# Selective state-space layer and dequantised feed-forward, pipelined over sequence chunks

A Trainium2 kernel in raw Bass, and a series of changes to it. Each change is traced through the code, then its result is given.

The sequence of 4096 rows is cut into 16 chunks of 256, and each chunk takes eight steps, one per pair of 128-channel tiles; S numbers the steps as `c * PAIRS + j`. In a scan step eight groups of four states run: ACT computes `dA`, Pool forms `dbx`, `dve` scans into the PSUM tensor `hps` (one 2 KiB bank per half) and multiplies into `hc`, Pool adds the halves into `half`, and PE accumulates them in `ysum`. Around these groups the engines interleave the input projection of the next chunk, the output projection of the previous chunk and the feed-forward of the one before that, with `g0`, `g1` and the idle half of `ysum` as shared PSUM banks. Every engine runs its own instruction stream, and only semaphores order them. Each compute semaphore starts at 1, so `after(n)` is reached by n increments, and `bank_uses` turns the planned bank jobs into counts for the release semaphores.

## The inputs

The reference program's inputs, by name, type and shape:

~~~text
L0_attn_hidden_states: float32 [1, 4096, 1024]
L0_attn_in_proj_w: float32 [1024, 4096]
L0_attn_conv_w: float32 [2048, 4]
L0_attn_conv_b: float32 [2048]
L0_attn_x_proj_w: float32 [96, 2048]
L0_attn_dt_proj_w: float32 [2048, 64]
L0_attn_dt_bias: float32 [2048]
L0_attn_A_log: float32 [2048, 16]
L0_attn_D_param: float32 [2048]
L0_attn_out_proj_w: float32 [1024, 2048]
L0_attn_dt_ln_w: float32 [64]
L0_attn_B_ln_w: float32 [16]
L0_attn_C_ln_w: float32 [16]
L0_ffn_q_scales: float32 [1024, 32]
L0_ffn_q_vals: int32 [1024, 32, 32]
L0_ffn_bias: float32 [1024]
~~~

## The kernel

This version passes the check below. Parts that the changes do not touch are left out, as marked.

~~~python
from contextlib import ExitStack
import concourse.bass as bass
from concourse import mybir
ALU = mybir.AluOpType
ACT = mybir.ActivationFunctionType
AX = mybir.AxisListType
F32 = mybir.dt.float32
I32 = mybir.dt.int32
ds = bass.ds
P = 128
L, H, DIN, N, R, KC = 4096, 1024, 2048, 16, 64, 4
QB = 32
G0, G1, SPARE = range(3)
T = 256
NC = L // T
TT = T // P
KH = H // P
PAIRS = DIN // (2 * P)
TILES = DIN // P
E = R + 2 * N
NQ = 4
GW = NQ * T
HALF = GW // 2
EPS_LN = 1e-5
EPS_RMS = 1e-6
ZERO_POINT = 128.0
# ... lines 27 to 36 left out
    def x_job(self, last):
        return self.looped or 0 <= self.c + (2 if last else 1) < NC
    def next_scan(self, last):
        return self.inproj if last else self.scan
# ... lines 41 to 58 left out
    def steps(self):
        return range(PAIRS - 1 if self.c == -2 else 0, PAIRS)
def after(n):
    return max(n, 0) + 1 if isinstance(n, int) else n + 1
def landed(n):
    return 16 * after(n)
LOOP = range(2, NC - 2)
def bank_uses(st, c, bank, j, job=None):
    def uses(i):
        one = Stages(i)
        return sum(len(one.jobs(bank, k)) for k in one.steps())
    kind = j if isinstance(j, int) else 1
    total = (0 if bank == G1 else 2) + sum(uses(i) for i in range(-2, c if isinstance(c, int) else LOOP[0]))
    if not isinstance(c, int):
        total = total + uses(LOOP[0]) * (c - LOOP[0])
    if isinstance(j, int):
        total = total + sum(len(st.jobs(bank, k)) for k in st.steps() if k < j)
    else:
        total = total + len(st.jobs(bank, 0)) + len(st.jobs(bank, 1)) * (j - 1)
    return total if job is None else total + st.jobs(bank, kind).index(job)
# ... lines 79 to 86 left out
def steps(eng, c, step):
    if isinstance(c, int) and c == -2:
        step(PAIRS - 1)
        return
    step(0)
    with eng.Fori(1, PAIRS - 2) as j:
        step(j)
    step(PAIRS - 2)
    step(PAIRS - 1)
def build_program(nc, x, win, wout, wf_codes, wf_scales, ffn_bias, xproj, dtw_in, convw_in, convb_in,
                  dtb_in, alog_in, dparam_in, lnw_in, out):
    ctx = ExitStack()
    with ctx:
        def sb(name, shape, dt=F32):
            return ctx.enter_context(nc.sbuf_tensor(name, shape, dt))
        def pb(name, shape):
            return ctx.enter_context(nc.psum_tensor(name, shape, F32))
        sems = []
        def sem(name):
            sems.append(ctx.enter_context(nc.semaphore(name)))
            return sems[-1]
        dma_sems = []
        def dsem(name):
            dma_sems.append(ctx.enter_context(nc.semaphore(name)))
            return dma_sems[-1]
        xc_dram = nc.dram_tensor("xc_scratch", (NC * PAIRS, P, 2 * T), F32, kind="Internal").ap()
        wf_dram = nc.dram_tensor("wf_scratch", (KH, P, KH * P), F32, kind="Internal").ap()
        bc_dram = nc.dram_tensor("bc_scratch", (NC, 2 * N, T), F32, kind="Internal").ap()
# ... lines 115 to 202 left out
            def _(sp):
                for s in sems:
                    sp.sem_inc(s, 1)
                for s in dma_sems:
                    sp.sem_inc(s, 16)
# ... lines 208 to 215 left out
        def _(sp):
# ... lines 217 to 224 left out
            def iteration(st, c):
# ... lines 226 to 231 left out
                def step(j):
                    S = c * PAIRS + j
# ... lines 234 to 263 left out
                    def next_f():
                        if nx.ffn:
                            sp.wait_ge(wf_st, landed(KH))
                            sp.wait_ge(f_mm, after(S - 2 * PAIRS + 1))
                            sp.dma_start(wf[:].rearrange("p a b -> p (a b)"), wf_dram[jn]).then_inc(wf_in, 16)
# ... lines 269 to 308 left out
        def _(pool):
            nc.gpsimd.memset(ident[:], 0.0).then_inc(id_zero, 1)
            nc.gpsimd.memset(eps_ln[:], EPS_LN).then_inc(zeroed, 1)
            nc.gpsimd.memset(eps_rms[:], EPS_RMS).then_inc(zeroed, 1)
            nc.gpsimd.memset(hstate[:], 0.0).then_inc(zeroed, 1)
            nc.gpsimd.memset(xhist[:], 0.0).then_inc(zeroed, 1)
            nc.gpsimd.memset(ssm[:], 0.0).then_inc(zeroed, 1)
            pool.wait_ge(id_zero, after(1))
            nc.gpsimd.affine_select(out=ident[:], in_=ident[:], compare_op=ALU.not_equal, fill=1.0, base=0,
                                    pattern=[[-1, P]], channel_multiplier=1).then_inc(id_ready, 1)
            def group_of_b(S, k, chunk):
                a, q = divmod(k, NQ)
                pool.wait_ge(scans, after(16 * S + 2 * (k - 1)))
                pool.wait_ge(bb_in[q], landed(chunk + 1))
                if k == 0:
                    pool.wait_ge(dtx_ready, after(S + 1))
                nc.gpsimd.tensor_tensor(
                    dbx[:, k % 2, :].rearrange("p (n t) -> p n t", n=NQ),
                    dtx[:, a * T:(a + 1) * T].unsqueeze(1).to_broadcast([P, NQ, T]),
                    bb[:, NQ * q:NQ * (q + 1), :], ALU.mult).then_inc(dbxs, 1)
            def group_sum(S, k):
                pool.wait_ge(hcs, after(16 * S + 2 * k + 2))
                pool.wait_ge(sum_mm, after(8 * S + k - 3))
                nc.gpsimd.tensor_tensor(half[:, k % 4, :], hc[:, k % 2, 0:HALF], hc[:, k % 2, HALF:GW],
                                        ALU.add).then_inc(halves, 1)
            def iteration(st, c):
                def step(j):
                    S = c * PAIRS + j
                    first, pre, last = (isinstance(j, int) and j == n for n in (0, PAIRS - 2, PAIRS - 1))
                    zz = st.next_scan(last)
                    def add_bias(tt):
                        if first and st.ffn:
                            pool.wait_ge(l2_ready, after(c - 1))
                            pool.wait_ge(consts_in, landed(8))
                            rows = x2[:, st.parity, tt * H:(tt + 1) * H]
                            nc.gpsimd.tensor_tensor(rows, rows, biasb[:], ALU.add).then_inc(bias_add, 1)
                    if st.scan:
                        for k in range(1, 7):
                            group_of_b(S, k, c)
                            group_sum(S, k - 1)
                            if k >= 5:
                                add_bias(k - 5)
                        group_of_b(S, 7, c)
                    elif st.ffn:
                        add_bias(0)
                        add_bias(1)
                    if zz:
                        pool.wait_ge(dt_ready, after(S + 2))
                        pool.wait_ge(xc_in, landed(S + 2))
                        pool.wait_ge(dbxs, after(8 * (S + 1)))
                        nc.gpsimd.tensor_tensor(dtx[:], dt[:, (j + 1) % 2, :], xcs[:, (j + 1) % 2, :],
                                                ALU.mult).then_inc(dtx_ready, 1)
                        group_of_b(S + 1, 0, c + 1 if last else c)
                    if st.scan:
                        group_sum(S, 6)
                        group_sum(S, 7)
                if st.scan:
                    steps(pool, c, step)
                elif st.inproj:
                    step(PAIRS - 1)
                elif st.ffn:
                    step(0)
            iterations(pool, iteration)
        @block.tensor
        def _(pe):
            def transposes(src, tt, i, g, done):
                for m in range(4):
                    kk = 4 * (i % 2) + m
                    mm = nc.tensor.transpose(g[:, m * P:(m + 1) * P], src[:, tt, kk * P:(kk + 1) * P], ident[:])
                mm.then_inc(done, 1)
            pe.wait_ge(id_ready, after(1))
            pe.wait_ge(l1_ready, after(1))
# ... lines 381 to 384 left out
            def iteration(st, c):
                def step(j):
                    S = c * PAIRS + j
                    first, pre, last = (isinstance(j, int) and j == n for n in (0, PAIRS - 2, PAIRS - 1))
                    zz = st.next_scan(last)
                    def earlier(bank, job):
                        return after(bank_uses(st, c, bank, j, job))
                    spare = ysum[:, ds((j + 1) % 2 * 2 * T, 2 * T)]
                    scanned = Stages(c - 1).scan if first and isinstance(c, int) else st.scan
                    def group_sum(SG, j_sum, k):
                        a, q = divmod(k, NQ)
                        pe.wait_ge(halves, after(8 * SG + k + 1))
                        for i in range(2):
                            mm = nc.tensor.matmul(ysum[:, ds(j_sum % 2 * 2 * T + a * T, T)], ident[:],
                                                  half[:, k % 4, i * T:(i + 1) * T],
                                                  start=(q == 0 and i == 0), stop=(q == NQ - 1 and i == 1))
                        mm.then_inc(sum_mm, 1)
                    def group(k):
                        if not st.scan:
                            return
                        if k == 0:
                            pe.wait_ge(spare_free, earlier(SPARE, None))
                            pe.wait_ge(y_ready, after(S - 1))
                        group_sum(S, j, k)
                    def in_proj(w, parity, done):
                        for a in range(2):
                            for kk in range(KH):
                                mm = nc.tensor.matmul(g0[:, a * T:(a + 1) * T], w[:, kk, a * P:(a + 1) * P],
                                                      xnT[:, parity, kk, :], start=(kk == 0), stop=(kk == KH - 1))
                        mm.then_inc(done, 1)
                    def dt_proj():
                        pe.wait_ge(dtw_in_s, landed(S + 2))
                        pe.wait_ge(ss_evac, after(c + 2 if last else c + 1))
                        pe.wait_ge(y_dve, after(S))
                        pe.wait_ge(spare_free, earlier(SPARE, "dt"))
                        for a in range(2):
                            mm = nc.tensor.matmul(spare[:, a * T:(a + 1) * T], dtw[:, a * P:(a + 1) * P],
                                                  ssmT[0:R, :], start=True, stop=True)
                        mm.then_inc(dt_mm, 1)
                    def out_proj(part):
                        if not st.outproj:
                            return
                        if part == 0:
                            pe.wait_ge(wo_in, landed(S - PAIRS + 1))
                            pe.wait_ge(y_ready, after(c * PAIRS - 1))
                            pe.wait_ge(g1_free, earlier(G1, "o"))
                        if part == 3:
                            pe.wait_ge(y_ready, after(c * PAIRS))
                        for kt in range(part * TILES // 4, (part + 1) * TILES // 4):
                            mm = nc.tensor.matmul(g1[:, 0:T], wo[:, kt, :],
                                                  ybuf[:, (1 - st.parity) * PAIRS + kt // 2,
                                                       (kt % 2) * T:(kt % 2 + 1) * T],
                                                  start=(kt == 0), stop=(kt == TILES - 1))
                        if part == 3:
                            mm.then_inc(o_mm, 1)
                    def ffn(tt):
                        if not st.ffn:
                            return
                        if tt == 0:
                            pe.wait_ge(wf_in, landed(S - 2 * PAIRS + 1))
                            pe.wait_ge(l2_evac, after(4 * (c - 1)))
                            pe.wait_ge(g1_free, earlier(G1, "f"))
                        for kk in range(KH):
                            mm = nc.tensor.matmul(g1[:, tt * P:(tt + 1) * P], x2nT[:, kk, tt * P:(tt + 1) * P],
                                                  wf[:, kk, :], start=(kk == 0), stop=(kk == KH - 1))
                        if tt == TT - 1:
                            mm.then_inc(f_mm, 1)
                    def norm2(i):
                        if not (first and st.ffn):
                            return
                        if i == 0:
                            pe.wait_ge(l2_ready, after(c - 1))
                            pe.wait_ge(y_dve, after(min(S, NC * PAIRS) if isinstance(S, int) else S))
                        pe.wait_ge((spare_free, g0_free)[i % 2], earlier((SPARE, G0)[i % 2], f"l2t{i}"))
                        transposes(xrow, i // 2, i, (spare, g0)[i % 2], l2_tr)
                    def norm1(i):
                        if not (pre and st.norm1):
                            return
                        if i == 0:
                            pe.wait_ge(l1_ready, after(c + 3))
                            pe.wait_ge(y_dve, after(S))
                        pe.wait_ge((spare_free, g0_free)[i % 2], earlier((SPARE, G0)[i % 2], f"l1t{i}"))
                        transposes(xrow, i // 2, i, (spare, g0)[i % 2], l1_tr)
                    if st.x_job(last):
                        pe.wait_ge(wx_in, landed(S + PAIRS + 2))
                        pe.wait_ge(l1_evac, after(4 * (c + 3 if last else c + 2)))
                        pe.wait_ge(g0_free, earlier(G0, "x"))
                        in_proj(wx, st.parity if last else 1 - st.parity, x_mm)
                    if scanned and not (first and isinstance(c, int) and c == 0):
                        group_sum(S - 1, j + 1, 6)
                        group_sum(S - 1, j + 1, 7)
                    if st.inproj:
                        pe.wait_ge(g1_free, earlier(G1, "xp"))
                        pe.wait_ge(xc_ready, after(S + PAIRS + 1))
                        for tt in range(TT):
                            for a in range(2):
                                mm = nc.tensor.matmul(g1[:, tt * E:(tt + 1) * E],
                                                      xcn[:, a * T + tt * P:a * T + (tt + 1) * P],
                                                      xprojw[:, 2 * j + a, :], start=(a == 0), stop=(a == 1))
                        mm.then_inc(xp_mm, 1)
                    group(0)
                    out_proj(0)
                    out_proj(1)
                    group(1)
                    if zz and not first and not last:
                        dt_proj()
                    norm2(0)
                    out_proj(2)
                    norm2(1)
                    if last and st.inproj:
                        pe.wait_ge(rms_ready, after(c + 2))
                        pe.wait_ge(g0_free, earlier(G0, "nt"))
                        for tt in range(TT):
                            mm = nc.tensor.transpose(g0[0:E, tt * P:(tt + 1) * P], ssn[:, tt, :], ident[:])
                        mm.then_inc(ss_tr, 1)
                    out_proj(3)
                    norm2(2)
                    group(2)
                    norm2(3)
                    if zz and last:
                        dt_proj()
                    if zz:
                        pe.wait_ge(wz_in, landed(S + 2))
                        pe.wait_ge(g0_free, earlier(G0, "z"))
                        in_proj(wz, 1 - st.parity if last else st.parity, z_mm)
                    group(3)
                    if zz and first:
                        dt_proj()
                    if st.outproj:
                        pe.wait_ge(o_evac, after(S - PAIRS + 1))
                        pe.wait_ge(g1_free, earlier(G1, "ot"))
                        for tt in range(TT):
                            mm = nc.tensor.transpose(g1[:, tt * P:(tt + 1) * P], ostage[:, tt * P:(tt + 1) * P],
                                                     ident[:])
                        mm.then_inc(o_tr, 1)
                    group(4)
                    ffn(0)
                    group(5)
                    norm1(0)
                    ffn(1)
                    norm1(1)
                    norm1(2)
                    norm1(3)
                steps(pe, c, step)
            iterations(pe, iteration)
        @block.scalar
        def _(act):
# ... lines 532 to 534 left out
            act.wait_ge(zeroed, after(5))
            def rstd(mv, r, stats, ln, ready, n):
                act.wait_ge(stats, after(n))
                nc.scalar.activation(r[:], mv[:, :, 1], ACT.Ln, bias=eps_ln[:]).then_inc(ln, 1)
                act.wait_ge(ln, after(n))
                nc.scalar.activation(r[:], r[:], ACT.Exp, scale=-0.5).then_inc(ready, 1)
# ... lines 541 to 550 left out
            def iteration(st, c):
                def step(j):
                    S = c * PAIRS + j
                    first, pre, last = (isinstance(j, int) and j == n for n in (0, PAIRS - 2, PAIRS - 1))
                    SX = S + PAIRS + 1
                    SN = S + 1
                    zz = st.next_scan(last)
                    jn = 0 if last else j + 1
                    def group(k):
                        if not st.scan:
                            return
                        a, q = divmod(k, NQ)
                        if k == 0:
                            act.wait_ge(dt_ready, after(S + 1))
                            act.wait_ge(a_ready, after(1))
                        for b in range(2):
                            act.wait_ge(scans, after(16 * S + 2 * k + b - 1))
                            for i in range(2):
                                n = NQ * q + 2 * b + i
                                at = (2 * b + i) * T
                                ins = nc.scalar.activation(dA[:, at:at + T], dt[:, j % 2, a * T:(a + 1) * T], ACT.Exp,
                                                           scale=a_neg[:, ds((2 * j + a) * N + n, 1)])
                            ins.then_inc(exps, 1)
                    def x_taps():
                        act.wait_ge(x_mm, after(SX + 1))
                        act.wait_ge(conv, after(6 * SX))
                        nc.scalar.copy(xpre[:, :, 0:KC - 1], xhist[:, ds(2 * jn, 2), :]).then_inc(hist_read, 1)
                        act.wait_ge(hist_read, after(SX + 1))
                        g = g0[:].rearrange("p (a t) -> p a t", a=2)
                        nc.scalar.copy(xpre[:, :, KC - 1:], g)
                        nc.scalar.copy(xhist[:, ds(2 * jn, 2), :], g[:, :, T - KC + 1:T]).then_inc(x_evac, 1)
                        act.wait_ge(x_evac, after(SX + 1))
                        act.sem_inc(g0_free, 1)
                        act.wait_ge(xp_mm, after(SX))
                        act.wait_ge(xc_st, landed(SX))
                        for a in range(2):
                            ins = nc.scalar.activation(xcn[:, a * T:(a + 1) * T], xpre[:, a, 0:T], ACT.Identity,
                                                       bias=convb[:, ds(2 * jn + a, 1)],
                                                       scale=convw[:, ds((2 * jn + a) * KC, 1)])
                        ins.then_inc(tap0, 1)
                    def x_sigmoid():
                        act.wait_ge(conv, after(6 * SX + 6))
                        act.wait_ge(xc_ready, after(SX))
                        nc.scalar.activation(ux[:], xcn[:], ACT.Abs).then_inc(ux_act, 1)
                        act.wait_ge(ux_act, after(3 * SX + 1))
                        nc.scalar.activation(ux[:], ux[:], ACT.Exp, scale=-1.0).then_inc(ux_act, 1)
                        act.wait_ge(ux_act, after(3 * SX + 2))
                        nc.scalar.activation(ux[:], ux[:], ACT.Ln, bias=1.0).then_inc(ux_act, 1)
# ... lines 599 to 616 left out
                    def z_out():
                        act.wait_ge(z_mm, after(SN + 1))
                        act.wait_ge(y_ready, after(SN - 1))
                        nc.scalar.copy(gate[:, (j + 1) % 2, :], g0[:]).then_inc(z_evac, 1)
                        act.wait_ge(z_evac, after(SN + 1))
                        act.sem_inc(g0_free, 1)
                    def z_sigmoid():
                        act.wait_ge(z_evac, after(SN + 1))
                        act.wait_ge(dt_ready, after(SN + 1))
                        act.sem_inc(z_go, 1)
                        nc.scalar.activation(uz[:], gate[:, (j + 1) % 2, :], ACT.Abs).then_inc(uz_act, 1)
                        act.wait_ge(uz_act, after(3 * SN + 1))
                        nc.scalar.activation(uz[:], uz[:], ACT.Exp, scale=-1.0).then_inc(uz_act, 1)
                        act.wait_ge(uz_act, after(3 * SN + 2))
                        nc.scalar.activation(uz[:], uz[:], ACT.Ln, bias=1.0).then_inc(uz_act, 1)
                    def norm1(i):
                        if pre and st.norm1:
                            if i == 0:
                                act.wait_ge(z_mm, after((c + 1) * PAIRS))
                            norm_evac(xnT[:, st.parity], 4 * (c + 2), i, spare1, l1_tr, l1_evac)
                    def norm2(i):
                        if first and st.ffn:
                            if i == 0:
                                act.wait_ge(f_mm, after(PAIRS * (c - 2)))
                            norm_evac(x2nT, 4 * (c - 2), i, spare1, l2_tr, l2_evac)
                    group(0)
                    if st.inproj:
                        act.wait_ge(xc_ready, after(SX))
                        act.dma_start(xc_dram[S + PAIRS], xcn[:]).then_inc(xc_st, 16)
                    group(1)
                    if st.scan:
                        act.wait_ge(mz_dve, after(S + 1))
                        nc.scalar.activation(uz[:], uz[:], ACT.Exp).then_inc(sz_act, 1)
                    if first and st.ffn:
                        rstd(mv2, rstd2, l2_stats, l2_ln, l2_r, c - 1)
                    group(2)
                    if last and st.inproj:
                        act.wait_ge(rms_dve, after(3 * (c + 1) + 3))
                        nc.scalar.activation(ssq[:, 0:2], ssq[:, 0:2], ACT.Ln, bias=eps_rms[:], scale=1.0 / R)
                        nc.scalar.activation(ssq[:, 2:6], ssq[:, 2:6], ACT.Ln, bias=eps_rms[:],
                                             scale=1.0 / N).then_inc(rms_ln, 1)
                        act.wait_ge(rms_ln, after(c + 2))
                        nc.scalar.activation(ssq[:], ssq[:], ACT.Exp, scale=-0.5).then_inc(rms_r, 1)
                    if st.x_job(last):
# ... lines 661 to 675 left out
                        dt_softplus()
                    norm2(2)
                    norm2(3)
                    if st.outproj:
                        act.wait_ge(o_mm, after(S - PAIRS + 1))
                        act.wait_ge(o_tr, after(S - PAIRS))
                        nc.scalar.copy(ostage[:], g1[:, 0:T]).then_inc(o_evac, 1)
                        act.wait_ge(o_evac, after(S - PAIRS + 1))
                        act.sem_inc(g1_free, 1)
                    if st.x_job(last):
                        x_sigmoid()
                    if pre and st.norm1:
                        rstd(mv1, rstd1, l1_stats, l1_ln, l1_r, c + 3)
                    group(5)
                    if zz and first:
                        dt_softplus()
                    group(6)
                    if zz:
                        z_out()
                        if not first:
                            z_sigmoid()
                    if st.x_job(last):
                        act.wait_ge(mx_dve, after(SX + 1))
                        nc.scalar.activation(ux[:], ux[:], ACT.Exp).then_inc(sx_act, 1)
                    group(7)
                    if zz and first:
                        z_sigmoid()
                    for i in range(4):
                        norm1(i)
                steps(act, c, step)
            iterations(act, iteration)
        @block.vector
        def _(dve):
            def stats(rows, bst, mv, mid, done, n):
                for tt in range(TT):
                    for h in range(2):
                        ins = nc.vector.bn_stats(bst[:, tt, 6 * h:6 * h + 6], rows(tt, h))
                ins.then_inc(mid, 1)
                dve.wait_ge(mid, after(n))
                dve.sem_inc(aggr_go, 1)
                for tt in range(TT):
                    ins = nc.vector.bn_aggr(mv[:, tt, :], bst[:, tt, :])
                ins.then_inc(done, 1)
            def norm1_stats(chunk):
                dve.wait_ge(xrow_in, landed(chunk + 1))
                stats(lambda tt, h: xrow[:, tt, h * 512:(h + 1) * 512], bst1, mv1, l1_dve, l1_stats, chunk + 1)
            def norm1_apply(chunk):
                dve.wait_ge(l1_r, after(chunk + 1))
                for tt in range(TT):
                    ins = nc.vector.tensor_scalar(xrow[:, tt, :], xrow[:, tt, :], mv1[:, tt, 0:1], rstd1[:, tt:tt + 1],
                                                  ALU.subtract, ALU.mult)
                ins.then_inc(l1_ready, 1)
            dve.wait_ge(a_exp, after(1))
            nc.vector.tensor_scalar(a_neg[:], a_neg[:], -1.0, None, ALU.mult).then_inc(a_ready, 1)
            norm1_stats(0)
            norm1_apply(0)
            dve.wait_ge(zeroed, after(5))
            def iteration(st, c):
                def step(j):
                    S = c * PAIRS + j
                    first, pre, last = (isinstance(j, int) and j == n for n in (0, PAIRS - 2, PAIRS - 1))
                    SX = S + PAIRS + 1
                    SN = S + 1
                    zz = st.next_scan(last)
                    jn = 0 if last else j + 1
                    def group(k):
                        if not st.scan:
                            return
                        a, q = divmod(k, NQ)
                        dve.wait_ge(dbxs, after(8 * S + k + 1))
                        for b in range(2):
                            dve.wait_ge(hcs, after(16 * S + 2 * k + b - 1))
                            dve.wait_ge(exps, after(16 * S + 2 * k + b + 1))
                            for m in (2 * b, 2 * b + 1):
                                ins = nc.vector.tensor_tensor_scan(
                                    hps[:, m * T:(m + 1) * T], dA[:, m * T:(m + 1) * T],
                                    dbx[:, k % 2, m * T:(m + 1) * T],
                                    hstate[:, ds((2 * j + a) * N + NQ * q + m, 1)], ALU.mult, ALU.add)
                            ins.then_inc(scans, 1)
                        dve.wait_ge(cb_in[q], landed(c + 1))
                        dve.wait_ge(halves, after(8 * S + k - 1))
                        for b in range(2):
                            dve.wait_ge(scans, after(16 * S + 2 * k + b + 1))
                            nc.vector.tensor_scalar(hstate[:, ds((2 * j + a) * N + NQ * q + 2 * b, 2)],
                                                    hps[:, b * HALF + T - 1:(b + 1) * HALF:T], 1.0, None, ALU.mult)
                            nc.vector.tensor_tensor(hc[:, k % 2, b * HALF:(b + 1) * HALF],
                                                    hps[:, b * HALF:(b + 1) * HALF],
                                                    cb[:, NQ * q + 2 * b:NQ * q + 2 * b + 2, :]
                                                    .rearrange("p n t -> p (n t)"), ALU.mult).then_inc(hcs, 1)
                    def y_gate(SP):
                        dve.wait_ge(xc_in, landed(SP + 1))
                        dve.wait_ge(sum_mm, after(8 * (SP + 1)))
                        dve.wait_ge(gate_ready, after(SP + 1))
                        for a in range(2):
                            ins = nc.vector.scalar_tensor_tensor(
                                scr[:, a * T:(a + 1) * T], xcs[:, (j + 1) % 2, a * T:(a + 1) * T],
                                dparam[:, ds(2 * ((j + PAIRS - 1) % PAIRS) + a, 1)],
                                ysum[:, ds(((j + 1) % 2) * 2 * T + a * T, T)], ALU.mult, ALU.add)
                        ins.then_inc(y_dve, 1)
                        dve.wait_ge(y_dve, after(SP + 1))
                        dve.wait_ge(o_mm, after(PAIRS * (c - 1)))
                        at = (1 - st.parity) * PAIRS + PAIRS - 1 if first else st.parity * PAIRS + j - 1
                        nc.vector.tensor_tensor(ybuf[:, ds(at, 1), :].rearrange("p a t -> p (a t)"),
                                                scr[:], gate[:, (j + 1) % 2, :], ALU.mult).then_inc(y_ready, 1)
                    def taps():
                        dve.wait_ge(tap0, after(SX + 1))
                        for i in range(6):
                            tap, a = 1 + i // 2, i % 2
                            if i >= 2:
                                dve.wait_ge(conv, after(6 * SX + i - 1))
                            nc.vector.scalar_tensor_tensor(
                                xcn[:, a * T:(a + 1) * T], xpre[:, a, tap:tap + T],
                                convw[:, ds((2 * jn + a) * KC + tap, 1)], xcn[:, a * T:(a + 1) * T],
                                ALU.mult, ALU.add).then_inc(conv, 1)
                    def dt_finish():
                        dve.wait_ge(ld_act, after(2 * SN + 2))
                        nc.vector.scalar_tensor_tensor(scr[:], scr[:], 1.0, ud[:], ALU.subtract, ALU.subtract
                                                       ).then_inc(dt_dve, 1)
                        nc.vector.tensor_tensor(ld[:], dt[:, (j + 1) % 2, :], ld[:], ALU.add).then_inc(dt_dve, 1)
                        dve.wait_ge(dt_dve, after(2 * SN + 2))
                        nc.vector.tensor_tensor(dt[:, (j + 1) % 2, :], ld[:], scr[:], ALU.subtract
                                                ).then_inc(dt_ready, 1)
                    def x_exponent():
                        dve.wait_ge(ux_act, after(3 * SX + 3))
                        nc.vector.scalar_tensor_tensor(ux[:], xcn[:], 0.0, ux[:], ALU.min, ALU.subtract
                                                       ).then_inc(mx_dve, 1)
                    def z_exponent():
                        dve.wait_ge(uz_act, after(3 * S + 3))
                        nc.vector.scalar_tensor_tensor(uz[:], gate[:, j % 2, :], 0.0, uz[:], ALU.min, ALU.subtract
                                                       ).then_inc(mz_dve, 1)
                    def x_silu():
                        dve.wait_ge(sx_act, after(SX + 1))
                        nc.vector.tensor_tensor(xcn[:], xcn[:], ux[:], ALU.mult).then_inc(xc_ready, 1)
                    def z_silu():
                        dve.wait_ge(sz_act, after(S + 1))
                        nc.vector.tensor_tensor(gate[:, j % 2, :], gate[:, j % 2, :], uz[:], ALU.mult
                                                ).then_inc(gate_ready, 1)
                    def block_add(chunk_parity, idx, col, before):
                        dve.wait_ge(before, after(idx + 1))
                        blk = x2[:, chunk_parity, :].rearrange("p (t h) -> p t h", t=TT)[:, :, ds(col * P, P)]
                        nc.vector.tensor_tensor(blk, g1[:, 0:TT * P].rearrange("p (t h) -> p t h", t=TT), blk, ALU.add
                                                ).then_inc(g1_free, 1)
                    def add_out_proj():
                        dve.wait_ge(xres_in, landed(c))
                        block_add(1 - st.parity, S - PAIRS, j, o_tr)
                    def add_ffn(SF, col):
                        dve.wait_ge(bias_add, after(2 * (c - 1)))
                        block_add(st.parity, SF - 2 * PAIRS, col, f_mm)
                    def add_x_proj():
                        dve.wait_ge(xp_mm, after(SX))
                        dve.wait_ge(ssm_clear, after(c + 1))
                        nc.vector.tensor_tensor(ssm[:], g1[:, 0:TT * E].rearrange("p (t e) -> p t e", t=TT), ssm[:],
                                                ALU.add).then_inc(g1_free, 1)
                    def rms_norms():
                        sq = scr[:, 0:TT * E].rearrange("p (t e) -> p t e", t=TT)
                        n = 3 * (c + 1)
                        dve.wait_ge(g1_free, after(bank_uses(st, c, G1, j, "xp") + 1))
                        dve.wait_ge(y_ready, after(S))
                        nc.vector.tensor_tensor(sq, ssm[:], ssm[:], ALU.mult).then_inc(rms_dve, 1)
                        dve.wait_ge(rms_dve, after(n + 1))
                        nc.vector.tensor_reduce(ssq[:, 0:2], sq[:, :, 0:R], AX.X, ALU.add).then_inc(rms_dve, 1)
                        nc.vector.tensor_reduce(ssq[:, 2:6].rearrange("p (t g) -> p t g", t=TT),
                                                sq[:, :, R:E].rearrange("p t (g n) -> p t g n", g=2), AX.X, ALU.add
                                                ).then_inc(rms_dve, 1)
                    def rms_apply():
                        dve.wait_ge(rms_r, after(c + 2))
                        dve.wait_ge(o_tr, after(c * PAIRS - 1))
                        nc.vector.tensor_tensor(ssn[:, :, 0:R], ssm[:, :, 0:R],
                                                ssq[:, 0:2].unsqueeze(2).to_broadcast([P, TT, R]), ALU.mult)
                        nc.vector.tensor_tensor(ssn[:, :, R:E].rearrange("p t (g n) -> p t g n", g=2),
                                                ssm[:, :, R:E].rearrange("p t (g n) -> p t g n", g=2),
                                                ssq[:, 2:6].rearrange("p (t g) -> p t g", t=TT).unsqueeze(3)
                                                .to_broadcast([P, TT, 2, N]), ALU.mult).then_inc(rms_ready, 1)
                        dve.wait_ge(rms_ready, after(c + 2))
                        nc.vector.memset(ssm[:], 0.0).then_inc(ssm_clear, 1)
                    def norm2_stats():
                        dve.wait_ge(g1_free, after(bank_uses(st, c, G1, 0)))
                        rows = x2[:, st.parity, :]
                        stats(lambda tt, h: rows[:, tt * H + h * 512:tt * H + (h + 1) * 512], bst2, mv2, l2_dve,
                              l2_stats, c - 1)
                    def norm2_apply():
                        dve.wait_ge(l2_r, after(c - 1))
                        dve.wait_ge(l1_tr, after(4 * (c + 2) if st.norm1 or isinstance(c, int) and c + 1 < NC else 4 * NC))
                        rows = x2[:, st.parity, :]
                        for tt in range(TT):
                            ins = nc.vector.tensor_scalar(xrow[:, tt, :], rows[:, tt * H:(tt + 1) * H], mv2[:, tt, 0:1],
                                                          rstd2[:, tt:tt + 1], ALU.subtract, ALU.mult)
                        ins.then_inc(l2_ready, 1)
                    def dequantise():
                        dve.wait_ge(codes_in, landed(j + 1))
                        dve.wait_ge(wf_st, landed(j))
                        nc.vector.tensor_scalar(dequant, codes, -ZERO_POINT, None, ALU.add).then_inc(deq_a, 1)
                        dve.wait_ge(deq_a, after(j + 1))
                        dve.wait_ge(scales_in, landed(4 * (j + 1)))
                        nc.vector.tensor_tensor(dequant, dequant, scales, ALU.mult).then_inc(deq_b, 1)
                    if isinstance(c, int) and c == -1:
                        dequantise()
                    group(0)
                    if st.ffn and not first:
                        add_ffn(S - 1, j - 1)
                    if st.scan:
                        z_exponent()
                    if first and st.ffn:
                        norm2_stats()
                    group(1)
                    if (st.scan and not (first and isinstance(c, int) and c == 0)) or (
                            first and isinstance(c, int) and c == NC):
                        y_gate(S - 1)
                    if st.inproj:
                        add_x_proj()
                        if last:
                            rms_norms()
                    group(2)
                    if last and st.inproj:
                        rms_apply()
                    if first and st.ffn:
                        norm2_apply()
                    if st.scan:
                        z_silu()
                    group(3)
                    if st.x_job(last):
                        taps()
                    if pre and st.norm1:
                        norm1_stats(c + 2)
                    group(4)
                    if zz and not first and not last:
                        dt_finish()
                    group(5)
                    if st.outproj:
                        add_out_proj()
                    if zz and last:
                        dt_finish()
                    if st.x_job(last):
                        x_exponent()
                    if pre and st.norm1:
                        norm1_apply(c + 2)
                    group(6)
                    if zz and first:
                        dt_finish()
                    group(7)
                    if st.x_job(last):
                        x_silu()
                    if last and st.ffn:
                        add_ffn(S, j)
                steps(dve, c, step)
            iterations(dve, iteration)
_IN_SHAPES = None
def _lay_out(inputs):
    import numpy as np
    def arr(name):
        return np.asarray(inputs[name])
    def by_tile(a):
        a = a.reshape(TILES, P, -1)
        return a.transpose(1, 0, 2).reshape(P, -1)
# ... lines 930 to 950 left out
def kernel(**inputs):
# ... lines 952 to 956 left out
    args = [nc.dram_tensor(f"in_{k}", v.shape, mybir.dt.from_np(v.dtype), kind="ExternalInput").ap()
            for k, v in laid.items()]
    out = nc.dram_tensor("out_0", (L, H), F32, kind="ExternalOutput").ap()
# ... lines 960 to 963 left out
~~~

## The check

Each version is built for the chip and then run in the instruction-level simulator with its race detector on. The run must end, and the outputs must be finite and agree with the reference within bounds. A version can fail by a data race (a PSUM bank conflict among them), a semaphore race, a deadlock, NaN or inf, wrong values, a read of memory that it has not written, or a refusal by the build. The simulator fills memory that was never written with NaN and refuses most reads of bytes that still belong to an earlier tile.

## Change 1, to the kernel above

~~~diff
--- before.py
+++ after.py
@@ -361,7 +361,6 @@
                         group_of_b(S + 1, 0, c + 1 if last else c)
                     if st.scan:
                         group_sum(S, 6)
-                        group_sum(S, 7)
                 if st.scan:
                     steps(pool, c, step)
                 elif st.inproj:
@@ -437,6 +436,15 @@
                                                   start=(kt == 0), stop=(kt == TILES - 1))
                         if part == 3:
                             mm.then_inc(o_mm, 1)
+                    def o_transpose():
+                        if not st.outproj:
+                            return
+                        pe.wait_ge(o_evac, after(S - PAIRS + 1))
+                        pe.wait_ge(g1_free, earlier(G1, "ot"))
+                        for tt in range(TT):
+                            mm = nc.tensor.transpose(g1[:, tt * P:(tt + 1) * P], ostage[:, tt * P:(tt + 1) * P],
+                                                     ident[:])
+                        mm.then_inc(o_tr, 1)
                     def ffn(tt):
                         if not st.ffn:
                             return
~~~

The change takes the call `group_sum(S, 7)` out of Pool's step and adds a function `o_transpose` to the tensor engine's code. Two things are to be checked: whether `halves` reaches the counts that `pe` and `dve` wait for in every scan step, and whether the `ostage` transposes are issued, with one `o_tr` increment, exactly once in each `st.outproj` step.

Pool's scan step now calls `group_sum` for k = 0 to 6, so `halves` gains seven per step while its waiters count eight. It stands at 8 after step 0. In step 1 `dve`'s `group(k)` needs 7 + k increments, and from k = 1 on `group_sum(1, k - 1)` supplies the last, so the step ends with `halves` at 15. PE's group-7 sum of step 0 is let through by `group_sum(1, 0)` and reads group 3's old data in slot 3 of `half`; such wrong values show only in a finished run.

In step 2 `dve` issues both pairs of scans of `group(0)` and then waits for `halves` at `after(15)` = 16. Pool's next increment is `group_sum(2, 0)`, which waits for `hcs` at `after(34)` = 35. `hcs` is 33, and its next two increments are the multiplications behind `dve`'s wait. PE waits for the same 16 in the group-6 sum of step 1. The circle is closed.

`o_transpose` is never called and the inline transposes stay, so `o_tr` still gains one in each `st.outproj` step.

Verdict: it deadlocks.

Result: the version deadlocked.

~~~text
DeadlockException: Deadlock detected!
simulate(): machine quiescent with 6 timeline(s) still parked — deadlock:
  Core 0: DVE waits for PL, PL waits for DVE.
  The program has branches, so an instruction said to be still to come may never run.
  Core 0: DVE is stuck at I-13580 (EventSemaphore, just before kernel.py:767): halves (Sem186) is 15 and must be >= 16. PL I-1383 (TensorTensor, kernel.py:332) adds 1 on each pass of its loop, and PL is stuck in that loop at I-20920; 160 more instructions would add to it.
  Core 0: PL is stuck at I-20920 (FusedRegOps, just before kernel.py:332): hcs (Sem163) is 33 and must be >= 35. DVE I-13582 (TensorTensor, kernel.py:769) adds 1 on each pass of its loop, and DVE is stuck in that loop at I-13580; 367 more instructions would add to it.
[cut]
~~~

## Change 2, to the kernel above

~~~diff
--- before.py
+++ after.py
@@ -343,13 +343,17 @@
                             rows = x2[:, st.parity, tt * H:(tt + 1) * H]
                             nc.gpsimd.tensor_tensor(rows, rows, biasb[:], ALU.add).then_inc(bias_add, 1)
                     if st.scan:
-                        for k in range(1, 7):
+                        for k in range(1, 8):
                             group_of_b(S, k, c)
-                            group_sum(S, k - 1)
-                            if k >= 5:
+                            if k >= 2:
+                                group_sum(S, k - 2)
+                            elif not (first and isinstance(c, int) and c == 0):
+                                group_sum(S - 1, 7)
+                            if k in (5, 6):
                                 add_bias(k - 5)
-                        group_of_b(S, 7, c)
-                    elif st.ffn:
+                    elif isinstance(c, int) and c == NC:
+                        group_sum(S - 1, 7)
+                    if not st.scan and st.ffn:
                         add_bias(0)
                         add_bias(1)
                     if zz:
@@ -361,7 +365,6 @@
                         group_of_b(S + 1, 0, c + 1 if last else c)
                     if st.scan:
                         group_sum(S, 6)
-                        group_sum(S, 7)
                 if st.scan:
                     steps(pool, c, step)
                 elif st.inproj:
@@ -484,10 +487,10 @@
                         mm.then_inc(xp_mm, 1)
                     group(0)
                     out_proj(0)
+                    if zz and not first and not last:
+                        dt_proj()
                     out_proj(1)
                     group(1)
-                    if zz and not first and not last:
-                        dt_proj()
                     norm2(0)
                     out_proj(2)
                     norm2(1)
@@ -878,13 +881,13 @@
                     if first and st.ffn:
                         norm2_stats()
                     group(1)
+                    if st.inproj:
+                        add_x_proj()
                     if (st.scan and not (first and isinstance(c, int) and c == 0)) or (
                             first and isinstance(c, int) and c == NC):
                         y_gate(S - 1)
-                    if st.inproj:
-                        add_x_proj()
-                        if last:
-                            rms_norms()
+                    if last and st.inproj:
+                        rms_norms()
                     group(2)
                     if last and st.inproj:
                         rms_apply()
~~~

The change moves Pool's eighth `group_sum` into the following step, issues the mid-step `dt_proj` before `out_proj(1)`, and places `add_x_proj` ahead of `y_gate`. Two things are to be checked: whether each group is summed into `half` exactly once and in order, including at `c == NC`, and whether the `y_dve` wait in `dt_proj` can be met before `pe` issues `group(1)`.

Pool's step S calls `group_sum(S - 1, 7)` at k = 1, sums groups 0 to 5 at k = 2 to 7, and calls `group_sum(S, 6)` after the loop. Only step 0 of chunk 0 skips the first call, and at `c == NC`, where S = 128, the `elif` branch sums group 7 of step 127. `halves` thus counts groups in order, eight per step. A slot of `half` is rewritten after `sum_mm` covers the sum four back. `dve`'s `group(1)` rewrites slot 1 of `hc` after 8S halves, which include the deferred sum. Each group is summed once.

`dt_proj` waits for `y_dve` at `after(S)`, given by `y_gate(S - 1)` behind `dve`'s `group(1)`. That group needs `group_sum(S - 1, 7)`, whose `sum_mm` count 8S - 4 belongs to step S - 1, and ACT's `group(1)`, which needs scans of `group(0)`. `add_x_proj` needs `xp_mm`, and `y_gate` needs 8S sums; PE issues both before `group(0)`. None of these needs PE's `group(1)`, so the wait is met.

Verdict: it passes the check.

Result: the version passed the check.

## Change 3, on top of change 2

~~~diff
--- before.py
+++ after.py
@@ -440,6 +440,15 @@
                                                   start=(kt == 0), stop=(kt == TILES - 1))
                         if part == 3:
                             mm.then_inc(o_mm, 1)
+                    def o_transpose():
+                        if not st.outproj:
+                            return
+                        pe.wait_ge(o_evac, after(S - PAIRS + 1))
+                        pe.wait_ge(g1_free, earlier(G1, "ot"))
+                        for tt in range(TT):
+                            mm = nc.tensor.transpose(g1[:, tt * P:(tt + 1) * P], ostage[:, tt * P:(tt + 1) * P],
+                                                     ident[:])
+                        mm.then_inc(o_tr, 1)
                     def ffn(tt):
                         if not st.ffn:
                             return
@@ -487,10 +496,10 @@
                         mm.then_inc(xp_mm, 1)
                     group(0)
                     out_proj(0)
+                    out_proj(1)
+                    group(1)
                     if zz and not first and not last:
                         dt_proj()
-                    out_proj(1)
-                    group(1)
                     norm2(0)
                     out_proj(2)
                     norm2(1)
@@ -511,15 +520,8 @@
                         pe.wait_ge(g0_free, earlier(G0, "z"))
                         in_proj(wz, 1 - st.parity if last else st.parity, z_mm)
                     group(3)
-                    if zz and first:
-                        dt_proj()
-                    if st.outproj:
-                        pe.wait_ge(o_evac, after(S - PAIRS + 1))
-                        pe.wait_ge(g1_free, earlier(G1, "ot"))
-                        for tt in range(TT):
-                            mm = nc.tensor.transpose(g1[:, tt * P:(tt + 1) * P], ostage[:, tt * P:(tt + 1) * P],
-                                                     ident[:])
-                        mm.then_inc(o_tr, 1)
+                    if not first:
+                        o_transpose()
                     group(4)
                     ffn(0)
                     group(5)
@@ -650,8 +652,6 @@
                     if st.scan:
                         act.wait_ge(mz_dve, after(S + 1))
                         nc.scalar.activation(uz[:], uz[:], ACT.Exp).then_inc(sz_act, 1)
-                    if first and st.ffn:
-                        rstd(mv2, rstd2, l2_stats, l2_ln, l2_r, c - 1)
                     group(2)
                     if last and st.inproj:
                         act.wait_ge(rms_dve, after(3 * (c + 1) + 3))
@@ -695,14 +695,16 @@
                     group(6)
                     if zz:
                         z_out()
-                        if not first:
+                        if not first and not last:
                             z_sigmoid()
                     if st.x_job(last):
                         act.wait_ge(mx_dve, after(SX + 1))
                         nc.scalar.activation(ux[:], ux[:], ACT.Exp).then_inc(sx_act, 1)
                     group(7)
-                    if zz and first:
+                    if zz and (first or last):
                         z_sigmoid()
+                    if last and st.outproj:
+                        rstd(mv2, rstd2, l2_stats, l2_ln, l2_r, c)
                     for i in range(4):
                         norm1(i)
                 steps(act, c, step)
@@ -852,10 +854,10 @@
                         dve.wait_ge(rms_ready, after(c + 2))
                         nc.vector.memset(ssm[:], 0.0).then_inc(ssm_clear, 1)
                     def norm2_stats():
-                        dve.wait_ge(g1_free, after(bank_uses(st, c, G1, 0)))
-                        rows = x2[:, st.parity, :]
+                        dve.wait_ge(g1_free, after(bank_uses(st, c, G1, j, "ot") + 1))
+                        rows = x2[:, 1 - st.parity, :]
                         stats(lambda tt, h: rows[:, tt * H + h * 512:tt * H + (h + 1) * 512], bst2, mv2, l2_dve,
-                              l2_stats, c - 1)
+                              l2_stats, c)
                     def norm2_apply():
                         dve.wait_ge(l2_r, after(c - 1))
                         dve.wait_ge(l1_tr, after(4 * (c + 2) if st.norm1 or isinstance(c, int) and c + 1 < NC else 4 * NC))
@@ -879,7 +881,7 @@
                     if st.scan:
                         z_exponent()
                     if first and st.ffn:
-                        norm2_stats()
+                        norm2_apply()
                     group(1)
                     if st.inproj:
                         add_x_proj()
@@ -891,15 +893,13 @@
                     group(2)
                     if last and st.inproj:
                         rms_apply()
-                    if first and st.ffn:
-                        norm2_apply()
                     if st.scan:
                         z_silu()
+                    if pre and st.norm1:
+                        norm1_stats(c + 2)
                     group(3)
                     if st.x_job(last):
                         taps()
-                    if pre and st.norm1:
-                        norm1_stats(c + 2)
                     group(4)
                     if zz and not first and not last:
                         dt_finish()
@@ -915,6 +915,8 @@
                     group(6)
                     if zz and first:
                         dt_finish()
+                    if last and st.outproj:
+                        norm2_stats()
                     group(7)
                     if st.x_job(last):
                         x_silu()
~~~

The change computes the second norm's statistics in the preceding chunk's last step, moves `norm2_apply`, `norm1_stats` and `z_sigmoid`, and reorders `dt_proj` and the output transposes, now in `o_transpose`. Two things are to be checked: whether `norm2_stats` reads completed `x2` rows and its `l2_stats` count matches `rstd` and `norm2_apply`, and whether `dt_mm` and `o_tr` advance in every step their waiters count.

`norm2_stats` now follows `add_out_proj` in the last step. It waits for `g1_free` one past the uses before `"ot"`, which is that addition's own increment, and reads `x2[:, 1 - st.parity, :]`, the rows `block_add` completed. `stats` and `rstd` count to `c`; `norm2_apply` one chunk later waits for `after(c - 1)`, the same number. This place holds.

On PE, `if zz and first: dt_proj()` is gone; the other two calls cover only middle and last steps. `dt_mm` starts at 1, and the last step of chunk -1 makes it 2. In step 0 of chunk 0 ACT still calls `dt_softplus()` after `group(5)`, for the second projection, and stops there with 12 `exps` increments given.

`dve`'s `group(6)` needs 13, and its `dt_finish()` stands behind it, so Pool waits for `dt_ready` at `after(2)`. PE's next `dt_proj` is in step 1, behind an x projection that needs the `g0` ACT's `z_out` would free after `group(6)`. The circle is closed. `o_transpose` is also skipped in first steps, but no printed wait needs an `o_tr` increment before S = 8.

Verdict: it deadlocks.

Result: the version deadlocked.

~~~text
DeadlockException: Deadlock detected!
simulate(): machine quiescent with 42 timeline(s) still parked — deadlock:
  core 0 I-1354: parked on SemWait { wait: SyncWait { sync_type: semaphore, id: 165, ant_name: Some("dt_ready"), wait_mode: sem_ge_imm, wait_value: Some(3), wait_reg: None }, receive_overhead_ns: 8 }
  core 0 I-13604: parked on SemWait { wait: SyncWait { sync_type: semaphore, id: 147, ant_name: Some("exps"), wait_mode: sem_ge_imm, wait_value: Some(14), wait_reg: None }, receive_overhead_ns: 7 }
  core 0 I-13605: parked on DeviceAcquire { device: Engine { engine: DVE, component: WAIT_STAGE }, role: OTHER, parts: DeviceParts { mask: 65535, mode: 0 } }
  core 0 I-13607: parked on DeviceAcquire { device: Engine { engine: DVE, component: WAIT_STAGE }, role: OTHER, parts: DeviceParts { mask: 65535, mode: 0 } }
[cut]
~~~
